# Expert-gate arithmetic for the next quad split between the Vector and Pool engines in the mixture phase

A Trainium2 kernel in raw Bass, reviewed for correctness before it was run.

## The reference

~~~python
import numpy as np
import jax
import jax.numpy as jnp
def _softmax(x, axis=-1):
    return jax.nn.softmax(x, axis=axis)
def _gelu(x):
    return jax.nn.gelu(x, approximate=True)
def _silu(x):
    return jax.nn.silu(x)
def _sigmoid(x):
    return jax.nn.sigmoid(x)
def _layernorm(x, axis=-1, eps=1e-05):
    m = jnp.mean(x, axis=axis, keepdims=True)
    v = jnp.var(x, axis=axis, keepdims=True)
    return (x - m) / jnp.sqrt(v + eps)
def _scatter_add(tgt, idx, src, axis=0):
    return tgt.at[idx].add(src)
def _segment_sum(src, seg, n):
    return jax.ops.segment_sum(src, seg, n)
kernel_name = 'mk_metaformer_d1_conv_nchw128_r4_4e395d'
def setup_inputs(seed: int=0):
    np.random.seed(seed)
    _w = jnp.asarray
    def _rec_inputs():
        import jax
        import jax.numpy as jnp
        _gk = jax.random.key(seed)
        x = -7.109e-05 + 0.9999 * jax.random.normal(jax.random.fold_in(_gk, 1), (8, 32, 64, 64), jnp.float32)
        return x
    x = _rec_inputs()
    def _L0_conv_setup():
        import jax, jax.numpy as jnp
        import numpy as np
        HEADS = 4
        WS = 8
        EPS = 1e-06
        key = jax.random.key(seed)
        k1, k2, k3 = jax.random.split(key, 3)
        B, C, H, W = (8, 32, 64, 64)
        x = jax.random.normal(k1, (B, C, H, W), dtype=jnp.float32)
        norm_w = jnp.ones((C,), dtype=jnp.float32)
        norm_b = jnp.zeros((C,), dtype=jnp.float32)
        qkv_w = jax.random.normal(k2, (3 * C, C), dtype=jnp.float32) * C ** (-0.5)
        qkv_b = jnp.zeros((3 * C,), dtype=jnp.float32)
        proj_w = jax.random.normal(k3, (C, C), dtype=jnp.float32) * C ** (-0.5)
        proj_b = jnp.zeros((C,), dtype=jnp.float32)
        return {'x': x, 'norm_w': norm_w, 'norm_b': norm_b, 'qkv_w': qkv_w, 'qkv_b': qkv_b, 'proj_w': proj_w, 'proj_b': proj_b}
    _L0_conv_all = _L0_conv_setup()
    _L0_conv_in = {k: v for k, v in _L0_conv_all.items() if k in ('norm_w', 'norm_b', 'qkv_w', 'qkv_b', 'proj_w', 'proj_b')}
    del _L0_conv_all
    def _L0_ffn_setup():
        import jax, jax.numpy as jnp
        import numpy as np
        B, N, D, C, E, K = (8, 2048, 32, 32, 8, 2)
        key = jax.random.key(seed)
        k0, k1, k2 = jax.random.split(key, 3)
        x = jax.random.normal(k0, (B, N, D), dtype=jnp.float32)
        router_w = jax.random.normal(k1, (D, E), dtype=jnp.float32) * 0.05
        router_b = jnp.zeros((E,), dtype=jnp.float32)
        expert_w = jax.random.normal(k2, (E, D, C), dtype=jnp.float32) * (1.0 / np.sqrt(D))
        expert_b = jnp.zeros((E, C), dtype=jnp.float32)
        return {'x': x, 'router_w': router_w, 'router_b': router_b, 'expert_w': expert_w, 'expert_b': expert_b}
    _L0_ffn_all = _L0_ffn_setup()
    _L0_ffn_in = {k: v for k, v in _L0_ffn_all.items() if k in ('router_w', 'router_b', 'expert_w', 'expert_b')}
    del _L0_ffn_all
    return {'x': x, 'L0_conv_norm_w': _L0_conv_in['norm_w'], 'L0_conv_norm_b': _L0_conv_in['norm_b'], 'L0_conv_qkv_w': _L0_conv_in['qkv_w'], 'L0_conv_qkv_b': _L0_conv_in['qkv_b'], 'L0_conv_proj_w': _L0_conv_in['proj_w'], 'L0_conv_proj_b': _L0_conv_in['proj_b'], 'L0_ffn_router_w': _L0_ffn_in['router_w'], 'L0_ffn_router_b': _L0_ffn_in['router_b'], 'L0_ffn_expert_w': _L0_ffn_in['expert_w'], 'L0_ffn_expert_b': _L0_ffn_in['expert_b']}
def reference(x, L0_conv_norm_w, L0_conv_norm_b, L0_conv_qkv_w, L0_conv_qkv_b, L0_conv_proj_w, L0_conv_proj_b, L0_ffn_router_w, L0_ffn_router_b, L0_ffn_expert_w, L0_ffn_expert_b):
    import jax
    import jax.numpy as jnp
    def _L0_conv_ref(x, norm_w, norm_b, qkv_w, qkv_b, proj_w, proj_b):
        import jax, jax.numpy as jnp
        import numpy as np
        HEADS = 4
        WS = 8
        EPS = 1e-06
        B, C, H, W = x.shape
        heads, ws = (HEADS, WS)
        d = C // heads
        Nh, Nw = (H // ws, W // ws)
        scale = d ** (-0.5)
        mean = x.mean(axis=(2, 3), keepdims=True)
        var = x.var(axis=(2, 3), keepdims=True)
        xn = (x - mean) / jnp.sqrt(var + EPS)
        xn = norm_w[None, :, None, None] * xn + norm_b[None, :, None, None]
        qkv = jnp.einsum('oc,bchw->bohw', qkv_w, xn) + qkv_b[None, :, None, None]
        q, k, v = jnp.split(qkv, 3, axis=1)
        def window(t):
            t = t.reshape(B, heads, d, Nh, ws, Nw, ws)
            t = t.transpose(0, 3, 5, 1, 4, 6, 2)
            return t.reshape(B, Nh, Nw, heads, ws * ws, d)
        qw, kw, vw = (window(q), window(k), window(v))
        attn = jax.nn.softmax(jnp.einsum('...qd,...kd->...qk', qw, kw) * scale, axis=-1)
        out = jnp.einsum('...qk,...kd->...qd', attn, vw)
        out = out.reshape(B, Nh, Nw, heads, ws, ws, d)
        out = out.transpose(0, 3, 6, 1, 4, 2, 5).reshape(B, C, H, W)
        out = jnp.einsum('oc,bchw->bohw', proj_w, out) + proj_b[None, :, None, None]
        return out
    def _L0_ffn_ref(x, router_w, router_b, expert_w, expert_b):
        import jax, jax.numpy as jnp
        import numpy as np
        B, N, D, C, E, K = (8, 2048, 32, 32, 8, 2)
        router_probs = jax.nn.softmax(x @ router_w + router_b, axis=-1)
        top_p, top_i = jax.lax.top_k(router_probs, K)
        top_p = top_p / jnp.sum(top_p, axis=-1, keepdims=True)
        expert_out = jnp.einsum('bnd,edc->bnec', x, expert_w) + expert_b
        gathered = jnp.take_along_axis(expert_out, top_i[..., None], axis=2)
        return jnp.einsum('bnk,bnkc->bnc', top_p, gathered)
    def _gn(v, G=32, eps=1e-05):
        B_, C_, H_, W_ = v.shape
        g = v.reshape(B_, G, C_ // G, H_, W_)
        m = jnp.mean(g, axis=(2, 3, 4), keepdims=True)
        s = jnp.var(g, axis=(2, 3, 4), keepdims=True)
        return ((g - m) / jnp.sqrt(s + eps)).reshape(v.shape)
    def _ln_c(v, eps=1e-06):
        m = jnp.mean(v, axis=1, keepdims=True)
        s = jnp.var(v, axis=1, keepdims=True)
        return (v - m) / jnp.sqrt(s + eps)
    def _ln_t(v, eps=1e-05):
        m = jnp.mean(v, axis=-1, keepdims=True)
        s = jnp.var(v, axis=-1, keepdims=True)
        return (v - m) / jnp.sqrt(s + eps)
    def _to_tokens(v):
        B_, C_, H_, W_ = v.shape
        return v.reshape(B_, C_, H_ * W_).transpose(0, 2, 1)
    def _from_tokens(t, like):
        B_, C_, H_, W_ = like.shape
        return t.transpose(0, 2, 1).reshape(B_, C_, H_, W_)
    x = x + _L0_conv_ref(_ln_c(x), L0_conv_norm_w, L0_conv_norm_b, L0_conv_qkv_w, L0_conv_qkv_b, L0_conv_proj_w, L0_conv_proj_b)
    t = _to_tokens(x)
    t = t + _L0_ffn_ref(_ln_t(t), L0_ffn_router_w, L0_ffn_router_b, L0_ffn_expert_w, L0_ffn_expert_b)
    x = _from_tokens(t, x)
    return x
_drawn_inputs = setup_inputs
def setup_inputs(seed=0):
    import zlib
    import numpy as np
    out = dict(_drawn_inputs(seed))
    spreads = {'L0_conv_norm_w': (1.0, 0.2),
     'L0_conv_norm_b': (0.0, 0.1),
     'L0_conv_qkv_b': (0.0, 0.1),
     'L0_conv_proj_b': (0.0, 0.1),
     'L0_ffn_router_b': (0.0, 0.1),
     'L0_ffn_expert_b': (0.0, 0.1)}
    factors = {}
    for name, (base, spread) in spreads.items():
        noise = np.random.default_rng([zlib.crc32(name.encode()), seed]).standard_normal(out[name].shape)
        drawn = base * np.exp(spread * noise) if base else spread * noise
        out[name] = jnp.asarray(drawn.astype(out[name].dtype))
    for name, factor in factors.items():
        out[name] = (out[name] * factor).astype(out[name].dtype)
    return out
~~~

## The kernel before

This version passed the check below.

Parts that the change does not touch are left out, as marked.

~~~python
from contextlib import ExitStack
import concourse.bass as bass
from concourse import mybir
B, C, H, W = 8, 32, 64, 64
HEADS, WS, E = 4, 8, 8
D = C // HEADS
TOK = WS * WS
NW = W // WS
P = 128
IMG = P // C
GROUPS = B // IMG
CHUNK = WS * W
BANDS = H // WS
CHUNKS = GROUPS * BANDS
QUAD = 4
QUADS = CHUNKS // QUAD
PAIRS = IMG // 2
HALVES = HEADS // 2
SPLITS = 3
SCALE = float(D) ** -0.5
EPS_CONV, EPS_FFN, EPS_INST = 1e-6, 1e-5, 1e-6
WEIGHTS = (("c_centre", (P,)), ("c_mean", (C,)), ("c_spread", (QUAD, P)), ("c_eps", (3,)),
# ... lines 23 to 26 left out
FAR = -3.0e38
F32 = mybir.dt.float32
BF16 = mybir.dt.bfloat16
ALU = mybir.AluOpType
ACT = mybir.ActivationFunctionType
AX = mybir.AxisListType
def metaformer_block(nc, io):
    x_v = io["x"].rearrange("(g b) c y x -> g (b c) (y x)", b=IMG)
    out_v = io["out"].rearrange("(g b) c (n y) x -> (b c) g n (y x)", b=IMG, y=WS)
    with ExitStack() as ctx:
        def sb(name, shape, dt=F32):
            return ctx.enter_context(nc.sbuf_tensor(name, shape, dt))
        def sem(name):
            return ctx.enter_context(nc.semaphore(name))
# ... lines 41 to 55 left out
        probs = sb("probs", [P, 4, CHUNK])
        scaled = [(shifted if k < IMG else probs)[:, k % IMG, :] for k in range(2 * IMG)]
        std = sb("std", [P, CHUNK])
        rstd = sb("rstd", [P, CHUNK])
# ... lines 60 to 68 left out
        neg_max = sb("neg_max", [P, 4, 2 * PAIRS * HEADS])
        gate_f32 = sb("gate_f32", [P, QUADS * CHUNK])
        gate_copy = [q_sb, k_sb]
        o_tok = sb("o_tok", [P, 2, 16, 32])
        o_rden = sb("o_rden", [P, 2, 32])
        o_norm = sb("o_norm", [P, 2, 8, 32])
        o_chan = sb("o_chan", [P, CHUNK])
        gate_parts = sb("gate_parts", [P, SPLITS, CHUNK], BF16)
        gate_rows = sb("gate_rows", [P, QUADS * QUAD * CHUNK], BF16)
        logit, logit_t, g_a, g_b, g_mask1, g_mask2, g_rest, gate_t = (
            v_flat[:, k * CHUNK:(k + 1) * CHUNK] for k in range(8))
        small = sb("small", [P, 9, CHUNK // E])
        weights = sb("weights_sb", [P, io["weights"].shape[1]])
        const, at = {}, 0
        for n, dims in WEIGHTS:
            cols = dims[0] * (dims[1] if len(dims) > 1 else 1)
            const[n] = weights[:, at:at + cols]
            if len(dims) > 1:
                const[n] = const[n].rearrange("p (a n) -> p a n", a=dims[0])
            at += cols
            if n == "c_eps":
# ... lines 90 to 94 left out
        psum = ctx.enter_context(nc.psum_tensor("psum", [P, 8, 512], F32))
        bank = [psum[:, i, :] for i in range(8)]
        SHARED, OUT_BANK, TURN_BANKS = 0, 1, (6, 7)
        score_banks = psum[:, 2:6, :]
        x_loaded = [sem(f"x_loaded{q}") for q in range(QUADS)]
        x_start_loaded = sem("x_start_loaded")
        first_loaded = sem("first_loaded")
# ... lines 102 to 105 left out
        def norm_sems(tag):
            return {n: sem(f"{tag}_{n}") for n in
                    ("centred_ps", "squared", "var_ps", "std_ready", "rstd_ready", "rstd_ps", "normed")}
        ln1, ln2 = norm_sems("ln1"), norm_sems("ln2")
# ... lines 110 to 122 left out
        k_masks = sem("k_masks")
        score_ps = sem("score_ps")
        max_done = sem("max_done")
        shifted_done = sem("shifted_done")
        turned_ps = sem("turned_ps")
        exp_done = sem("exp_done")
        pv_ps = sem("pv_ps")
        o_turned = sem("o_turned")
        o_recip = sem("o_recip")
        o_normed = sem("o_normed")
        o_back = sem("o_back")
        proj_ps = sem("proj_ps")
        x2_done = sem("x2_done")
        logits_ps = sem("logits_ps")
        gate_step = sem("gate_step")
        gate_exp = sem("gate_exp")
        gates_in = [sem(f"gates_in{j}") for j in range(QUAD)]
        x_rep_in = [sem(f"x_rep_in{u}") for u in range(2)]
        x_rep_pool = sem("x_rep_pool")
        gate_ps = sem("gate_ps")
        scaled_done = sem("scaled_done")
        gate_copied = sem("gate_copied")
        pool_scaled = sem("pool_scaled")
        y_step = sem("y_step")
        summed = sem("summed")
        stored = sem("stored")
        out_free = sem("out_free")
        XC, NORMED, X2, TURNED, EXP, SC, Y, PS, SUM, OUT, ONE = 2, 4, 3, 2, 2, 2, 2, 2, 2, 2, 1
        GATE_OPS = 26
        POOL_IMAGES = 1
        REPEATS = (IMG * IMG * 16, (IMG - POOL_IMAGES) * IMG * 16)
        DVE_UNITS = 2 * IMG - 2
        ACT_STEPS = (0, 21, 22, 24)
        block = ctx.enter_context(nc.Block())
        @block.sync
        def _(sp):
            per = BANDS // QUAD
            start = 2 * CHUNK
            sp.dma_start(stage[:, 0:start], x_v[0, :, 0:start]).then_inc(x_start_loaded, 16)
            for q in range(QUADS):
                skip = start if q == 0 else 0
                sp.dma_start(stage[:, q * QUAD * CHUNK + skip:(q + 1) * QUAD * CHUNK],
                             x_v[q // per, :, (q % per) * QUAD * CHUNK + skip:(q % per + 1) * QUAD * CHUNK]
                             ).then_inc(x_loaded[q], 16)
            def move_gates(ats):
                for j, at in enumerate(ats):
                    for s in range(SPLITS):
                        sp.dma_start(gate_rows[32 * s:32 * s + 32, bass.ds(at, CHUNK)],
                                     gate_parts[32 * j:32 * j + 32, s, :]).then_inc(gates_in[j], 16)
            def repeat_tokens(at, pair):
                for b in range(IMG if pair == 0 else IMG - POOL_IMAGES):
                    for e in range(IMG):
                        sp.dma_start(x_rep[32 * e:32 * e + 32, pair, b, :, :].rearrange("p j n -> p (j n)"),
                                     t_norm[32 * b:32 * b + 32, bass.ds(at, 2 * CHUNK)]).then_inc(x_rep_in[pair], 16)
            first = [j * CHUNK for j in range(QUAD)]
            sp.wait_ge(ln2["normed"], QUAD + NORMED)
            repeat_tokens(first[0], 0)
            repeat_tokens(first[2], 1)
            sp.wait_ge(filled, 4)
            sp.wait_ge(gate_step, GATE_OPS + ONE)
            move_gates(first)
            with sp.Fori(0, QUADS - 1) as q:
                used0, used1 = sp.snap(q * (2 * QUAD) + (4 + Y)), sp.snap(q * (2 * QUAD) + (8 + Y))
                split = sp.snap(q * GATE_OPS + (2 * GATE_OPS + ONE))
                ats = [sp.snap(q * (QUAD * CHUNK) + (QUAD + j) * CHUNK) for j in range(QUAD)]
                sp.wait_ge(y_step, used0)
                repeat_tokens(ats[0], 0)
                sp.wait_ge(gate_step, split)
                move_gates(ats)
                sp.wait_ge(y_step, used1)
                repeat_tokens(ats[2], 1)
        @block.gpsimd
        def _(pool):
            pool.sem_inc(out_free, OUT)
            pool.sem_inc(pool_scaled, PS)
            pool.memset(v_flat, 0.0).then_inc(filled, 1)
            pool.wait_ge(filled, 1)
            for b in range(2):
                pool.memset(v_cols[b * 64:b * 64 + 64, :, :, b, 1, :].rearrange("p u g d -> p (u g) d"),
                            1.0).then_inc(filled, 1)
                pool.wait_ge(filled, 2 + b)
            pool.wait_ge(x_start_loaded, 16)
            for q in range(QUADS):
                pool.wait_ge(x_loaded[q], 16)
                with pool.Fori(q * QUAD, (q + 1) * QUAD) as c:
                    pool.tensor_copy(
                        x_win[:, bass.ds(c * CHUNK, CHUNK)].rearrange("p (win y x) -> p win y x", win=NW, y=WS),
                        stage[:, bass.ds(c * CHUNK, CHUNK)].rearrange("p (y win x) -> p win y x", win=NW, y=WS),
                    ).then_inc(x_win_ready, 1)
            pool.memset(gate_rows[:, :], 0.0).then_inc(filled, 1)
            def divide(n, hf):
                pool.wait_ge(o_recip, n * 2 + (hf + 1))
                t = o_tok[:, hf, :, :]
                for p in range(PAIRS):
                    last = pool.tensor_tensor(
                        o_norm[:, hf, :, p * 16:p * 16 + 16].rearrange("p g (b d) -> p g b d", b=2),
                        t[:, p * 8:p * 8 + 8, :].rearrange("p g (b n d) -> p g b n d", b=2, n=2)[:, :, :, 0, :],
                        o_rden[:, hf, p * 16:p * 16 + 16].rearrange("p (g b) -> p g b", b=2).unsqueeze(3)
                        .to_broadcast([P, 8, 2, D]), ALU.mult)
                last.then_inc(o_normed, 1)
            with pool.Fori(0, CHUNKS) as n:
                for hf in range(2):
                    divide(n, hf)
            def scale(quad, j, i):
                c = quad * QUAD + j
                if j % 2 == 0 and i == 0:
                    pool.wait_ge(x_rep_in[j // 2], quad * REPEATS[j // 2] + REPEATS[j // 2])
                pool.wait_ge(gate_copied, c * 2 + (i + 1))
                pool.wait_ge(y_step, c * 2 + (i + 1))
                pool.tensor_tensor(scaled[i * IMG], x_rep[:, j // 2, 0, j % 2, :], gate_copy[i][:, :],
                                   ALU.mult).then_inc(pool_scaled, 1)
            def store(quad, half, j):
                c = quad * (2 * QUAD) + (half * QUAD + j)
                pool.wait_ge(summed, c + (1 + SUM))
                pool.dma_start(out_v[:, bass.ds(quad, 1), half * QUAD + j, :].rearrange("p a n -> p (a n)"),
                               out_sb[:, j % 2, :]).then_inc(stored, 16)
            def left(quad, half, j):
                pool.wait_ge(stored, quad * (2 * QUAD * 16) + (half * QUAD + j + 1) * 16)
                pool.sem_inc(out_free, 1)
            def repeat_tokens(quad, b):
                at = (quad * QUAD + 2) * CHUNK
                pool.wait_ge(y_step, quad * (2 * QUAD) + Y)
                for e in range(IMG):
                    pool.dma_start(x_rep[32 * e:32 * e + 32, 1, b, :, :].rearrange("p j n -> p (j n)"),
                                   t_norm[32 * b:32 * b + 32, bass.ds(at, 2 * CHUNK)]).then_inc(x_rep_pool, 16)
            with pool.Fori(0, QUADS // 2) as i:
                for u in range(2):
                    for j in range(QUAD):
                        scale(i * 2 + u, j, 0)
                        if j >= 1:
                            store(i, u, j - 1)
                        scale(i * 2 + u, j, 1)
                        if j >= 1:
                            left(i, u, j - 1)
                        if j == 0 and u == 1:
                            left(i, 0, QUAD - 1)
                        if j < POOL_IMAGES:
                            repeat_tokens(i * 2 + u, IMG - 1 - j)
                    store(i, u, QUAD - 1)
                left(i, 1, QUAD - 1)
        def cols(half):
            return slice(0, CHUNK) if half is None else slice(half * CHUNK // 2, (half + 1) * CHUNK // 2)
        def centre(pe, sems, quad, j, source, half=None, banks=(0, 1)):
            c = quad * QUAD + j
            if half != 1:
                pe.wait_ge(sems["squared"], c + (1 + XC - len(banks)))
            one = nc.tensor.matmul(bank[banks[j % len(banks)]][:, cols(half)], const["c_centre"][:, :], source(c, half),
                                   start=True, stop=True)
            if half != 0:
                one.then_inc(sems["centred_ps"], 1)
        def variances(pe, sems, quad, at=2):
            pe.wait_ge(sems["std_ready"], quad + ONE)
            pe.wait_ge(sems["squared"], quad * QUAD + (QUAD + XC))
            for j in range(QUAD):
                last = nc.tensor.matmul(bank[at][32 * j:32 * j + 32, :], const["c_mean"][:, :], squares[:, j, :],
                                        start=True, stop=True)
            last.then_inc(sems["var_ps"], 1)
        def spread(pe, sems, quad, j, banks, half=None, rhs=None):
            c = quad * QUAD + j
            if j == 0:
                pe.wait_ge(sems["rstd_ready"], quad + (1 + ONE))
            if half != 1:
                pe.wait_ge(sems["normed"], c + (1 + NORMED - len(banks)))
            one = nc.tensor.matmul(bank[banks[j % len(banks)]][:, cols(half)], const["c_spread"][:, j, :],
                                   rstd[:, cols(half)] if rhs is None else rhs, start=True, stop=True)
            if half != 0:
                one.then_inc(sems["rstd_ps"], 1)
        def square(act, sems, quad, j, target, banks=(0, 1)):
# ... lines 291 to 294 left out
            if j == 0:
                act.wait_ge(sems["var_ps"], quad + ONE)
            nc.scalar.activation(squares[:, j, :], centred[:, :], ACT.Square).then_inc(sems["squared"], 1)
        def deviations(act, sems, quad, eps, at=2):
            act.wait_ge(sems["var_ps"], quad + (1 + ONE))
            act.wait_ge(sems["rstd_ready"], quad + ONE)
            nc.scalar.activation(std[:, :], bank[at][:, :], ACT.Sqrt, bias=eps).then_inc(sems["std_ready"], 1)
        def reciprocals(dve, sems, quad):
            dve.wait_ge(sems["std_ready"], quad + (1 + ONE))
            dve.wait_ge(sems["rstd_ps"], quad * QUAD + ONE)
            nc.vector.reciprocal(rstd[:, :], std[:, :]).then_inc(sems["rstd_ready"], 1)
        def normalise(dve, sems, quad, j, target, banks):
            c = quad * QUAD + j
            at = bass.ds(c * CHUNK, CHUNK)
            dve.wait_ge(sems["rstd_ps"], c + (1 + ONE))
            nc.vector.tensor_tensor(target[:, at], target[:, at], bank[banks[j % len(banks)]][:, :],
                                    ALU.mult).then_inc(sems["normed"], 1)
        LN1_BANKS, LN2_BANKS, LN2_FIRST = (3, 4, 5, 6), (3, 0, 1), (3, 4, 5)
        def gate_bank(k, deep):
            return bank[(4, 5, 0, 1)[k % 4] if deep else 4 + k % 2][:, :]
        @block.tensor
        def _(pe):
            for s, k in ((proj_ps, ONE), (ln1["var_ps"], ONE), (ln2["var_ps"], ONE),
                         (ln1["rstd_ps"], ONE), (ln2["rstd_ps"], ONE)):
                pe.sem_inc(s, k)
            pe.sem_inc(y_step, Y)
            pe.sem_inc(turned_ps, TURNED)
            def natural(c, half):
                return stage[:, bass.ds(c * CHUNK, CHUNK)].rearrange("p (y win x) -> p win y x", win=NW, y=WS)
            pe.wait_ge(first_loaded, 16)
            def spread_first(quad, j):
                spread(pe, ln1, quad, j, LN1_BANKS, rhs=rstd_first[:, bass.ds(quad * CHUNK, CHUNK)])
            for q in range(2):
                for j in range(QUAD):
                    if q == 0 and j == 0:
                        pe.wait_ge(x_start_loaded, 16)
                    if j == (2 if q == 0 else 0):
                        pe.wait_ge(x_loaded[q], 16)
                    centre(pe, ln1, q, j, natural)
                variances(pe, ln1, q)
            for q in range(2, QUADS):
                pe.wait_ge(x_loaded[q], 16)
            with pe.Fori(0, QUADS - 2) as q:
                for j in range(QUAD):
                    spread_first(q, j)
                    centre(pe, ln1, q + 2, j, natural)
                variances(pe, ln1, q + 2)
            pe.wait_ge(weights_loaded, 16)
            nc.tensor.matmul(bank[7][:, 0:1], const["c_wp"][:, :], const["c_vb"][:, :],
                             start=True, stop=True).then_inc(bias_ps, 1)
            def queries(m):
                pe.wait_ge(x_cur_ready, m + 1)
                pe.wait_ge(x2_done, m + 1)
                nc.tensor.matmul(bank[0][:, :], const["c_wq"][:, :], x_cur[:, :],
                                 start=True, stop=True).then_inc(q_ps, 1)
            def keys(m):
                pe.wait_ge(q_done, m + 1)
                nc.tensor.matmul(bank[0][:, :], const["c_wk"][:, :], x_cur[:, :],
                                 start=True, stop=True).then_inc(k_ps, 1)
            def values(m):
                pe.wait_ge(k_done, m + 1)
                for w in range(NW):
                    for hl in range(2):
                        last = nc.tensor.matmul(bank[SHARED][64 * hl:64 * hl + 64, w * 64:w * 64 + 64],
                                                x_cur[:, w * TOK:w * TOK + TOK], const["c_wv"][:, hl, :],
                                                start=True, stop=True)
                last.then_inc(v_ps, 1)
# ... lines 362 to 409 left out
            def chunk(m, u, first=False, final=False):
                before = (m - 1, 1 - u)
                for hf in range(2):
# ... lines 413 to 444 left out
                    if hf == 1 and not first:
                        if final:
                            pe.wait_ge(ln2["std_ready"], 1 + ONE)
                        else:
                            pe.wait_ge(v_done, m * 2 + 4)
# ... lines 450 to 478 left out
            def router(quad, j, half=None):
                pe.wait_ge(ln2["normed"], quad * QUAD + (j + 1 + NORMED))
                if j == 0 and half != 1:
                    pe.wait_ge(ln2["std_ready"], quad + (1 + ONE))
                at = cols(half)
                one = nc.tensor.matmul(bank[2][:, at], const["c_router"][:, j, :],
# ... lines 485 to 515 left out
            def next_norm(quad, at):
                if at < 2 * QUAD:
                    centre(pe, ln2, quad, at // 2, tokens, half=at % 2)
                if at == 8:
                    pe.wait_ge(gate_step, (quad - 1) * GATE_OPS + (1 + ONE))
                    variances(pe, ln2, quad)
                if 0 <= at - 11 < 2 * QUAD:
# ... lines 523 to 544 left out
            for j in range(QUAD):
                centre(pe, ln2, 1, j, tokens)
            pe.wait_ge(gate_step, 1 + ONE)
            variances(pe, ln2, 1)
            for j in range(QUAD):
# ... lines 550 to 558 left out
        def _(act):
# ... lines 560 to 588 left out
            def copy_keys(m):
                act.wait_ge(k_ps, m + 1)
                act.wait_ge(k_masks, m)
                nc.scalar.activation(k_sb[:, :], bank[0][:, :], ACT.Identity,
                                     bias=const["c_kb"][:, 0:1]).then_inc(k_done, 1)
            def mask_keys(m, u, h):
                if h == 0:
# ... lines 596 to 668 left out
            def gate_exps(quad):
                act.wait_ge(gate_step, quad * GATE_OPS + (10 + ONE))
                nc.scalar.activation(small[:, 5, :], small[:, 4, :], ACT.Exp).then_inc(gate_exp, 1)
            def gate_logits(quad):
                act.wait_ge(logits_ps, quad + 1)
                nc.scalar.activation(logit, bank[2][:, :], ACT.Identity, bias=const["c_rb"][:, 0:1]
                                     ).then_inc(gate_step, 1)
            def gate_copies(quad, step, first=False):
                if step != 22:
                    act.wait_ge(gate_step, quad * GATE_OPS + (step + ONE))
                if step == 22 and not first:
                    for j in range(QUAD):
# ... lines 681 to 685 left out
                if step == 24:
                    one = nc.scalar.activation(gate_parts[:, 1, :], g_a, ACT.Copy)
                one.then_inc(gate_step, 1)
            def copy_gates(quad, j, i):
                c = quad * QUAD + j
                act.wait_ge(gate_ps, c * 8 + (i * IMG + 1))
                act.wait_ge(pool_scaled, c * 2 + (i + 1))
                nc.scalar.activation(gate_copy[i][:, :], bank[4][:, :], ACT.Copy).then_inc(gate_copied, 1)
            def mixture(quad, gate_next=False, norm_next=False):
                if gate_next:
                    gate_logits(quad + 1)
# ... lines 697 to 719 left out
        def _(dve):
            for s, k in ((ln1["normed"], NORMED), (ln2["normed"], NORMED), (x2_done, X2),
                         (scaled_done, SC), (summed, SUM), (gate_step, ONE),
                         (ln1["rstd_ready"], ONE), (ln2["rstd_ready"], ONE)):
                dve.sem_inc(s, k)
            def statistics(c):
# ... lines 726 to 732 left out
            def instance_affine(g):
                dve.wait_ge(inst_std, g + 1)
                nc.vector.reciprocal(inst[:, 1, g:g + 1], inst[:, 0, g:g + 1]).then_inc(inst_step, 1)
                dve.wait_ge(inst_step, g * 4 + 2)
                nc.vector.tensor_scalar(inst[:, 2, g:g + 1], inst[:, 1, g:g + 1], const["c_nw"][:, 0:1], None,
                                        ALU.mult).then_inc(inst_step, 1)
                dve.wait_ge(inst_step, g * 4 + 3)
                nc.vector.tensor_tensor(inst[:, 3, g:g + 1], moments[:, g, 0:1], inst[:, 2, g:g + 1],
                                        ALU.mult).then_inc(inst_step, 1)
                dve.wait_ge(inst_step, g * 4 + 4)
                at = slice(g * BANDS, (g + 1) * BANDS)
                nc.vector.tensor_copy(inst_s[:, at], inst[:, 2, g:g + 1].to_broadcast([P, BANDS]))
                nc.vector.tensor_scalar(inst_t[:, at], inst[:, 3, g:g + 1].to_broadcast([P, BANDS]),
                                        -1.0, const["c_nb"][:, 0:1], ALU.mult, ALU.add).then_inc(affine_ready, 1)
            def first_norm(quad):
                for j in range(QUAD):
                    normalise(dve, ln1, quad, j, act_all, LN1_BANKS)
            def reciprocals_first(quad):
                dve.wait_ge(ln1["std_ready"], quad + (1 + ONE))
                nc.vector.reciprocal(rstd_first[:, bass.ds(quad * CHUNK, CHUNK)], std[:, :]
                                     ).then_inc(ln1["rstd_ready"], 1)
            reciprocals_first(0)
            with dve.Fori(0, QUADS - 2) as q:
                reciprocals_first(q + 1)
                first_norm(q)
                for j in range(QUAD):
                    statistics(q * QUAD + j)
            dve.wait_ge(weights_loaded, 16)
            nc.vector.tensor_scalar(qb_scaled[:, :], const["c_qb"][:, :], SCALE, None, ALU.mult)
            instance_moments(0)
            reciprocals_first(QUADS - 1)
            instance_affine(0)
            first_norm(QUADS - 2)
            for j in range(QUAD):
                statistics((QUADS - 2) * QUAD + j)
            for j in range(QUAD):
                normalise(dve, ln1, QUADS - 1, j, act_all, LN1_BANKS)
                if j >= 1:
                    statistics((QUADS - 1) * QUAD + j - 1)
            dve.wait_ge(bias_ps, 1)
            nc.vector.tensor_tensor(proj_bias[:, :], bank[7][:, 0:1], const["c_pb"][:, :],
                                    ALU.add).then_inc(biases_ready, 1)
            statistics(CHUNKS - 1)
# ... lines 776 to 778 left out
            def shift(m, hf, pp):
# ... lines 780 to 786 left out
                nc.vector.tensor_tensor(shifted_unit[:, unit % 2, :, :, :], t,
                                        m_t.unsqueeze(3).to_broadcast([P, IMG, HEADS, TOK]),
                                        ALU.add).then_inc(shifted_done, 1)
            def divide(n, hf):
# ... lines 791 to 796 left out
            def turn_back(n, hf):
                dve.wait_ge(o_normed, n * 2 + (hf + 1))
                dve.wait_ge(proj_ps, n + ONE)
                nc.vector.transpose(o_chan[:, hf * 256:hf * 256 + 256],
                                    o_norm[:, hf, :, :].rearrange("p g c -> p (g c)")).then_inc(o_back, 1)
            def residual(n, bank_at=0):
                dve.wait_ge(proj_ps, n + 1 + ONE)
                at = bass.ds(n * CHUNK, CHUNK)
                nc.vector.scalar_tensor_tensor(out=act_all[:, at], in0=bank[bank_at][:, :], scalar=proj_bias[:, 0:1],
                                               in1=x_win[:, at], op0=ALU.add, op1=ALU.add).then_inc(x2_done, 1)
            def chunk(m, first=False, final=False):
                for hf in range(2):
                    shift(m, hf, 0)
                    if not first:
                        turn_back(m - 1, hf)
                    shift(m, hf, 1)
                    if hf == 0 and first:
                        instance_affine(1)
                    if hf == 0 and not first:
                        divide(m - 1, 1)
                    if hf == 1:
                        divide(m, 0)
                    if hf == 1 and not first:
                        residual(m - 1)
                if final:
                    reciprocals(dve, ln2, 0)
            chunk(0, first=True)
            with dve.Fori(0, CHUNKS // 2 - 1) as i:
                chunk(i * 2 + 1)
                chunk(i * 2 + 2)
            chunk(CHUNKS - 1, final=True)
            for j in range(QUAD):
                normalise(dve, ln2, 0, j, t_norm, LN2_FIRST)
            divide(CHUNKS - 1, 1)
            turn_back(CHUNKS - 1, 0)
            turn_back(CHUNKS - 1, 1)
            def wide(k):
                return small[:, k, :].unsqueeze(2).to_broadcast([P, CHUNK // E, E])
            def g(t):
                return t.rearrange("p (g e) -> p g e", e=E)
            v = nc.vector
            rank8 = const["c_rank"][:, :].unsqueeze(1).to_broadcast([P, CHUNK // E, E])
            best, second, best_rank, second_rank, gap, e_gap, total, p_best, p_second = range(9)
            def gates(quad, n):
                dve.wait_ge(gate_step, quad * GATE_OPS + (n + ONE))
                if n == 1:
                    one = v.transpose(logit_t, logit)
                elif n == 2:
                    one = v.tensor_reduce(small[:, best, :], g(logit_t), AX.X, ALU.max)
                elif n == 3:
                    one = v.tensor_tensor(g(g_a), g(logit_t), wide(best), ALU.is_equal)
                elif n == 4:
                    one = v.tensor_tensor(g(g_b), g(g_a), rank8, ALU.mult)
                elif n == 5:
                    one = v.tensor_reduce(small[:, best_rank, :], g(g_b), AX.X, ALU.max)
                elif n == 6:
                    one = v.tensor_tensor(g(g_mask1), g(g_b), wide(best_rank), ALU.is_equal)
                elif n == 7:
                    one = v.scalar_tensor_tensor(out=g_rest, in0=g_mask1, scalar=FAR, in1=logit_t,
                                                 op0=ALU.mult, op1=ALU.add)
                elif n == 8:
                    one = v.tensor_reduce(small[:, second, :], g(g_rest), AX.X, ALU.max)
                elif n == 9:
                    one = v.tensor_tensor(small[:, gap, :], small[:, second, :], small[:, best, :], ALU.subtract)
                elif n == 10:
                    one = v.tensor_tensor(g(g_a), g(g_rest), wide(second), ALU.is_equal)
                elif n == 11:
                    one = v.tensor_tensor(g(g_b), g(g_a), rank8, ALU.mult)
                elif n == 12:
                    one = v.tensor_reduce(small[:, second_rank, :], g(g_b), AX.X, ALU.max)
                elif n == 13:
                    one = v.tensor_tensor(g(g_mask2), g(g_b), wide(second_rank), ALU.is_equal)
                elif n == 14:
                    dve.wait_ge(gate_exp, quad + 1)
                    one = v.tensor_scalar(small[:, total, :], small[:, e_gap, :], 1.0, None, ALU.add)
                elif n == 15:
                    one = v.reciprocal(small[:, p_best, :], small[:, total, :])
                elif n == 16:
                    one = v.tensor_tensor(small[:, p_second, :], small[:, e_gap, :], small[:, p_best, :], ALU.mult)
                elif n == 17:
                    one = v.tensor_tensor(g(g_a), g(g_mask1), wide(p_best), ALU.mult)
                elif n == 18:
                    one = v.tensor_tensor(g(g_b), g(g_mask2), wide(p_second), ALU.mult)
                elif n == 19:
                    one = v.tensor_tensor(gate_t, g_a, g_b, ALU.add)
                elif n == 20:
                    one = v.transpose(g_rest, gate_t)
                elif n == 23:
                    one = v.tensor_tensor(g_a, g_rest, gate_parts[:, 0, :], ALU.subtract)
                elif n == GATE_OPS - 1:
                    one = v.tensor_tensor(gate_parts[:, 2, :], g_a, gate_parts[:, 1, :], ALU.subtract)
                one.then_inc(gate_step, 1)
            def combine(quad, j):
                c = quad * QUAD + j
                dve.wait_ge(y_step, c * 2 + (2 + Y))
                dve.wait_ge(out_free, c + 1)
                nc.vector.tensor_tensor(
                    out_sb[:, j % 2, :].rearrange("p (y win x) -> p win y x", win=NW, y=WS),
                    bank[6 + j % 2][:, :].rearrange("p (win y x) -> p win y x", win=NW, y=WS),
                    act_all[:, bass.ds(c * CHUNK, CHUNK)].rearrange("p (win y x) -> p win y x", win=NW, y=WS),
                    ALU.add).then_inc(summed, 1)
            def mixture(quad, gate_next=False, norm_next=False):
                for j in range(QUAD):
                    c = quad * QUAD + j
                    if j % 2 == 0:
                        dve.wait_ge(x_rep_in[j // 2], quad * REPEATS[j // 2] + REPEATS[j // 2])
                    if j == 2:
                        dve.wait_ge(x_rep_pool, quad * (POOL_IMAGES * IMG * 16) + POOL_IMAGES * IMG * 16)
                    for k in range(2 * IMG):
                        n = j * 2 * IMG + k
                        if k % IMG == 1:
                            dve.wait_ge(y_step, c * 2 + (k // IMG + 1))
                        if k % IMG != 0:
                            dve.wait_ge(gate_ps, c * 8 + (k + 1))
                            nc.vector.tensor_tensor(scaled[k], x_rep[:, j // 2, k % IMG, j % 2, :],
                                                    gate_bank(k, not norm_next), ALU.mult).then_inc(scaled_done, 1)
                        if gate_next and n < GATE_OPS and n not in ACT_STEPS:
                            gates(quad + 1, n)
                        if norm_next and n == 10:
                            reciprocals(dve, ln2, quad + 2)
                        if norm_next and n in (13, 15, 17, 19):
                            normalise(dve, ln2, quad + 2, (n - 13) // 2, t_norm, LN2_BANKS)
                        if k == IMG - 1 and j >= 1:
                            combine(quad, j - 1)
                combine(quad, QUAD - 1)
            for n in range(GATE_OPS):
                if n == 14:
                    residual(CHUNKS - 1, bank_at=5)
                if n == 16:
                    reciprocals(dve, ln2, 1)
                if n not in ACT_STEPS:
                    gates(0, n)
            for j in range(QUAD):
                normalise(dve, ln2, 1, j, t_norm, LN2_BANKS)
            with dve.Fori(0, QUADS - 2) as q:
                mixture(q, gate_next=True, norm_next=True)
            mixture(QUADS - 2, gate_next=True)
            mixture(QUADS - 1)
def _layout(i):
    import numpy as np
    f = np.float32
    eye = np.eye(IMG, dtype=f)
    w = {k[len("L0_"):]: np.asarray(v) for k, v in i.items() if k != "x"}
    qkv = w["conv_qkv_w"].reshape(3, C, C)
    qkv_b = w["conv_qkv_b"].reshape(3, C)
    def per_image(block):
        out = np.zeros((IMG, block.shape[0], IMG, block.shape[1]), f)
        for b in range(IMG):
            out[b, :, b, :] = block
        return out.reshape(IMG * block.shape[0], IMG * block.shape[1])
    def column(v):
        return np.tile(v, IMG).reshape(P, 1)
# ... lines 949 to 970 left out
    c = {
# ... lines 972 to 974 left out
        "c_eps": np.tile(np.array([EPS_CONV, EPS_FFN, EPS_INST], f), (P, 1)),
# ... lines 976 to 981 left out
        "c_router": router.reshape(P, QUAD, P), "c_rb": np.tile(w["ffn_router_b"], P // E).reshape(P, 1),
        "c_rank": np.tile(np.arange(E, 0, -1, dtype=f), (P, 1)),
        "c_we": w["ffn_expert_w"].reshape(2, P, C).transpose(1, 0, 2),
        "c_eb": eb.reshape(P, QUAD, P),
    }
    return {"x": np.asarray(i["x"]), "gate_sel": gate.reshape(P, 2 * IMG * P),
            "weights": np.concatenate([c[n].reshape(P, -1) for n, _ in WEIGHTS], axis=1)}
def kernel(**inputs):
    import numpy as _np
    import concourse.bacc as _bacc
    from concourse import mybir as _mybir
    from concourse.bass_utils import run_bass_kernel_spmd as _run
    nc = _bacc.Bacc("TRN2", target_bir_lowering=False, num_devices=1)
    arrays = {n: _np.ascontiguousarray(a) for n, a in _layout(inputs).items()}
    io = {n: nc.dram_tensor(n if n != "x" else "in_x", a.shape, _mybir.dt.from_np(a.dtype), kind="ExternalInput").ap()
          for n, a in arrays.items()}
    io["out"] = nc.dram_tensor("out_0", (B, C, H, W), _mybir.dt.float32, kind="ExternalOutput").ap()
    metaformer_block(nc, io)
    r = _run(nc, [{(n if n != "x" else "in_x"): a for n, a in arrays.items()}], core_ids=[0])
    return r.results[0]["out_0"]
~~~

## The change

The Vector engine carries most of the mixture phase, so five of the 26 gate steps for the next quad (4, 11, 18, 23 and 25) move to Pool. They are two rank products, one probability product and the two subtractions that split the gate into bf16 parts. They keep their places in the `gate_step` chain, and each of the five still waits for the one before it. Pool's mixture loop becomes a Python loop so that the last quad can leave the steps out, and the helpers `wide`, `g` and `rank8` move up so that both engines can use them.

~~~diff
--- before.py
+++ after.py
@@ -152,8 +152,14 @@
         POOL_IMAGES = 1
         REPEATS = (IMG * IMG * 16, (IMG - POOL_IMAGES) * IMG * 16)
         DVE_UNITS = 2 * IMG - 2
         ACT_STEPS = (0, 21, 22, 24)
+        POOL_STEPS = (4, 11, 18, 23, 25)
+        def wide(k):
+            return small[:, k, :].unsqueeze(2).to_broadcast([P, CHUNK // E, E])
+        def g(t):
+            return t.rearrange("p (g e) -> p g e", e=E)
+        rank8 = const["c_rank"][:, :].unsqueeze(1).to_broadcast([P, CHUNK // E, E])
         block = ctx.enter_context(nc.Block())
         @block.sync
         def _(sp):
             per = BANDS // QUAD
@@ -244,15 +250,35 @@
                 pool.wait_ge(y_step, quad * (2 * QUAD) + Y)
                 for e in range(IMG):
                     pool.dma_start(x_rep[32 * e:32 * e + 32, 1, b, :, :].rearrange("p j n -> p (j n)"),
                                    t_norm[32 * b:32 * b + 32, bass.ds(at, 2 * CHUNK)]).then_inc(x_rep_pool, 16)
-            with pool.Fori(0, QUADS // 2) as i:
+            def gate_products(quad, n):
+                pool.wait_ge(gate_step, quad * GATE_OPS + (n + ONE))
+                if n in (4, 11):
+                    one = pool.tensor_tensor(g(g_b), g(g_a), rank8, ALU.mult)
+                elif n == 18:
+                    one = pool.tensor_tensor(g(g_b), g(g_mask2), wide(8), ALU.mult)
+                elif n == 23:
+                    one = pool.tensor_tensor(g_a, g_rest, gate_parts[:, 0, :], ALU.subtract)
+                else:
+                    one = pool.tensor_tensor(gate_parts[:, 2, :], g_a, gate_parts[:, 1, :], ALU.subtract)
+                one.then_inc(gate_step, 1)
+            for i in range(QUADS // 2):
                 for u in range(2):
+                    more = i * 2 + u + 1 < QUADS
                     for j in range(QUAD):
                         scale(i * 2 + u, j, 0)
+                        if more and j == 2:
+                            gate_products(i * 2 + u + 1, 18)
+                        if more and j == 3:
+                            gate_products(i * 2 + u + 1, 25)
                         if j >= 1:
                             store(i, u, j - 1)
+                        if more and j < 2:
+                            gate_products(i * 2 + u + 1, (4, 11)[j])
                         scale(i * 2 + u, j, 1)
+                        if more and j == 2:
+                            gate_products(i * 2 + u + 1, 23)
                         if j >= 1:
                             left(i, u, j - 1)
                         if j == 0 and u == 1:
                             left(i, 0, QUAD - 1)
@@ -829,14 +855,9 @@
                 normalise(dve, ln2, 0, j, t_norm, LN2_FIRST)
             divide(CHUNKS - 1, 1)
             turn_back(CHUNKS - 1, 0)
             turn_back(CHUNKS - 1, 1)
-            def wide(k):
-                return small[:, k, :].unsqueeze(2).to_broadcast([P, CHUNK // E, E])
-            def g(t):
-                return t.rearrange("p (g e) -> p g e", e=E)
             v = nc.vector
-            rank8 = const["c_rank"][:, :].unsqueeze(1).to_broadcast([P, CHUNK // E, E])
             best, second, best_rank, second_rank, gap, e_gap, total, p_best, p_second = range(9)
             def gates(quad, n):
                 dve.wait_ge(gate_step, quad * GATE_OPS + (n + ONE))
                 if n == 1:
@@ -909,9 +930,9 @@
                         if k % IMG != 0:
                             dve.wait_ge(gate_ps, c * 8 + (k + 1))
                             nc.vector.tensor_tensor(scaled[k], x_rep[:, j // 2, k % IMG, j % 2, :],
                                                     gate_bank(k, not norm_next), ALU.mult).then_inc(scaled_done, 1)
-                        if gate_next and n < GATE_OPS and n not in ACT_STEPS:
+                        if gate_next and n < GATE_OPS and n not in ACT_STEPS + POOL_STEPS:
                             gates(quad + 1, n)
                         if norm_next and n == 10:
                             reciprocals(dve, ln2, quad + 2)
                         if norm_next and n in (13, 15, 17, 19):
~~~

## The check

The check is the build for the chip, then a run in the instruction-level simulator with its race detector on. The run must end, and the outputs must be finite and agree with the reference within bounds. The ways it can end:

A. it passes
B. a data race: two accesses to the same memory (SBUF, PSUM or DRAM) that nothing orders, a PSUM bank conflict among them
C. a semaphore race: a wait that different increments can meet, or an increment or clear that is not ordered with a wait and can change what the wait sees
D. deadlock or hang: instructions wait on each other for ever, whether the build finds the cycle, the simulator stops, or the run times out
E. NaN or inf turns up in an output or on the way
F. wrong values: finite, but they differ from the reference by more than the check allows
G. a read of memory that was never written or still holds another tile's data, or an access out of bounds
H. the build refuses the kernel: no space, an operand or instruction that the hardware rules do not allow, or a check of the builder such as low-precision accumulation
I. the chip stops the program with an error

## The review, before the run

**Step counts.** Quad 0 still runs in the Vector prologue, which skips only `ACT_STEPS`. For quads 1 to 3, Vector skips `ACT_STEPS + POOL_STEPS`. Pool issues 4, 11, 18, 23 and 25 once each while `more` holds, which is for mixtures 0, 1 and 2. Each quad therefore still gets 26 increments.

**Operands.** `wide(8)` is `p_second`. `rank8`, `g_a` and `small` exist before the block. All operands are in SBUF, and mixed fp32/bf16 operands with mult and subtract should be legal on Pool. The rank products are exact, and the split subtractions keep their formula. Pool reads `c_rank` without its own `weights_loaded` wait, but step 3 on Vector comes after that wait.

**Buffers inside one quad.** `g_a`, `g_b`, `g_rest` and `small` pass between engines only through `gate_step` (and `gate_exp` for the row of `small` that ACT writes), and each Pool step waits for `quad * GATE_OPS + (n + ONE)`. The old `gate_parts` reads by DMA are covered by the waits before step 22. These are safe.

**Unrolled Pool loop.** The offsets become plain integers, and the `stored`, `out_free` and `x_rep_pool` totals do not change.

**Deadlock.**
- Step 4 needs Vector n=3 and comes before `scale(.,0,1)`. Vector n=5 then waits for it.
- Step 11 follows `store(0)`, whose combine is at n=11. Vector waits for step 11 at n=12.
- Step 18 follows `scale(.,2,0)` and needs n=17. Vector waits at n=19, before `combine(1)`, which `store(1)` needs.
- Step 23 needs ACT 22, and step 25 needs ACT 24. Under the old bank-4 reuse, ACT 24 had to come before `copy_gates(.,3,1)`.

No cycle appears, although part of the ACT and PE order is left out.

**Between quads: the least trusted place.** `gate_logits` increments `gate_step` as step 0, but it waits only on `logits_ps`. Nothing in it waits for step 25 of the previous quad.

In the old code step 25 sat on Vector at n=25, ahead of the n=26 multiply. In the two-bank mode, PE could refill bank 4 for n=28 only after n=26. `copy_gates(quad,3,1)` waited for that `gate_ps`, and ACT reached the next `gate_logits` only afterwards. The order came from this side path.

Now Vector does not wait for step 25. Pool runs it after `scale(.,3,0)` and before `scale(.,3,1)`. `copy_gates(quad,3,1)` waits for `pool_scaled >= c*2+2`. With two initial credits, that covers scales only up to `scale(.,2,1)`, two scales too early. Its `gate_ps` needs at most `scale(.,3,0)`, which precedes step 25. ACT can therefore reach the next `gate_logits` while step 25 is still pending.

With numbers for gate quad 1: after step 24 the count is 1+26+25 = 52. SP waits for `split` = 53 and then runs `move_gates`. Either Pool's step 25 or ACT's step 0 of quad 2 can supply the 53rd increment. If ACT supplies it, the DMA reads `gate_parts[:, 2, :]` while Pool may still be writing it. Gate quad 2 has the same exposure at 79.

One thing could close this. The last router matmul, which raises `logits_ps`, could follow PE's use of `scale(.,3,1)`. The router's position is in the lines left out. The normalisations at n=13, 15, 17 and 19 suggest that it ends earlier, around n=21 to 24. By a rough time estimate, Pool usually finishes about a microsecond before ACT. Values would then come out right, but the ordering would not be guaranteed, and a detector that checks which increments can meet a wait should object.

Chances: A 34%, B 8%, C 44%, D 6%, E 1%, F 3%, G 1%, H 2%, I 1%.

Forecast: C

## The result

The version failed with a semaphore race.

~~~text
SemaphoreRace: Activation (I-2657) increments semaphore 151:gate_step from 53 to 54 and is not ordered after SP (I-3896)'s wait for it >= 53, which can be met by Pool (I-408) (incremented it to 53) and also by this update: on hardware the wait may pass after either.
~~~

## The repair

A later version passed the same check. Against the failing version:

~~~diff
--- before.py
+++ after.py
@@ -691,18 +691,19 @@
             def layer_norm(quad):
                 for j in range(QUAD):
                     square(act, ln2, quad, j, t_norm)
                 deviations(act, ln2, quad, const["c_eps"][:, 1:2])
             def gate_exps(quad):
                 act.wait_ge(gate_step, quad * GATE_OPS + (10 + ONE))
                 nc.scalar.activation(small[:, 5, :], small[:, 4, :], ACT.Exp).then_inc(gate_exp, 1)
             def gate_logits(quad):
                 act.wait_ge(logits_ps, quad + 1)
+                act.wait_ge(gate_step, quad * GATE_OPS + ONE)
                 nc.scalar.activation(logit, bank[2][:, :], ACT.Identity, bias=const["c_rb"][:, 0:1]
                                      ).then_inc(gate_step, 1)
             def gate_copies(quad, step, first=False):
                 if step != 22:
                     act.wait_ge(gate_step, quad * GATE_OPS + (step + ONE))
                 if step == 22 and not first:
                     for j in range(QUAD):
                         act.wait_ge(gates_in[j], quad * (SPLITS * 16))
                 if step == 21:
~~~

## Why

**The fault.** The change moves the last gate step of a quad, step 25, from Vector to Pool. The first step of the next quad stays on ACT. In the failing version that first step was:

`act.wait_ge(logits_ps, quad + 1)` followed by the activation with `.then_inc(gate_step, 1)`.

It does not wait on `gate_step` at all. The other steps shown wait for their predecessor's count on `gate_step`. Step 22 skips that wait, and it is one of the `ACT_STEPS` that run on ACT, as is step 21. Step 0 is therefore the link where the chain across quads was never written down.

**The arithmetic.** `gate_step` starts at `ONE` = 1, and each quad adds `GATE_OPS` = 26.
- After gate quad 0 the count is 27.
- After step 24 of gate quad 1 it is 52.
- Pool's step 25 makes it 53.
- ACT's step 0 for gate quad 2 makes it 54.

On the first trip of its loop SP waits for `split` = 2 * 26 + 1 = 53 and then calls `move_gates`. If ACT's step 0 ran before Pool's step 25, ACT would supply the 53rd increment and Pool the 54th.

In the simulated run Pool came first, which is why the message says Pool "incremented it to 53" and Activation went "from 53 to 54". The detector objects because nothing forces that order.

**Why no side path closes it.** In ACT's `mixture`, `gate_logits(quad + 1)` comes at the head, so step 0 of gate quad 2 follows ACT's work for mixture 0. The wait on Pool's multiplies printed there is `pool_scaled >= c * 2 + (i + 1)`. For c = 3 and i = 1 that is 8. With the `PS` = 2 credits it covers six scales, up to `scale(0, 2, 1)`.

Pool issues step 25 after the seventh, `scale(0, 3, 0)`. The wait on `logits_ps` depends on PE lines that are not all printed. The tool message shows that they do not order the two either.

In the earlier version step 25 sat in Vector's program order at n = 25, before the multiply at n = 26. That version passed. The likely indirect order ran through `scaled_done`, PE's refill of bank 4, and `gate_ps`. The PE part of that path is not printed.

**The repair.** One line is added:

`act.wait_ge(gate_step, quad * GATE_OPS + ONE)`

For `quad` = 2 this is 53, so ACT cannot increment until all 26 steps of gate quad 1 have been counted, Pool's step 25 included. Only Pool can then raise the count from 52 to 53, so SP's wait has one possible source.

This cures the fault and does not merely silence the check. Once SP's wait passes, `gate_parts[:, 2, :]` has been written. For `quad` = 3 the same line asks for 79, which matches SP's second `split`. For `quad` = 0 it asks for 1, which the initial credit already meets. The repair has no other line, and it leaves the steps on Pool.

**Not settled.** The tool reported only the 53 case. By count the 79 case is identical, but no run reported it. SP's third `split`, 105, has no later step 0 to confuse it. Whether the ambiguous order would ever occur under chip timing is not shown.

## On a chip

It could do harm: if ACT's increment came first, SP's wait would pass at 53 and its DMA could copy `gate_parts[:, 2, :]` while Pool's step 25 was still writing it or had not begun, so the third bf16 part of the gates could be stale or mixed. This rests on the code and on the Trainium skill, "Trainium Architecture — The Big Picture", which says that engines run in parallel and synchronise only through semaphores. No chip run is shown; a wrong third part is a small term of the split, so the numerical error might be slight.

## The review in hindsight

The review was right in cause, number and letter. The deciding step was to look past the 26 increments per quad to the seam between quads: "`gate_logits` increments `gate_step` as step 0, but it waits only on `logits_ps`. Nothing in it waits for step 25 of the previous quad." It then counted the `pool_scaled` credits to show that ACT's last `copy_gates` does not cover step 25. It also named the exact value, 53, and both engines able to supply it.

One statement lacked support: "Pool usually finishes about a microsecond before ACT" was given without working. The run shows that Pool's increment came first, but not by how much. The point did not carry the forecast.

## What to carry to other kernels

When steps of a shared counting semaphore move to another engine, list for every increment the wait, or the program order of one engine's compute instructions (a DMA queue's order does not order its completions, and a `sem_inc` does not wait for the compute before it), that places it after the previous one, including the link from the last step of one round to the first step of the next. A chain can hold across rounds only through a side path of the old engine's program order, and moving a step can remove that path without touching the line that lacks the wait. A correct total per round does not help: a wait is ambiguous if two unordered increments can each bring the count to its threshold without the other. Putting the predecessor's count as an explicit wait on the first step closed it here.
